# A change to a kernel

A Trainium2 kernel in raw Bass for eight cores. Each change is traced through the code before it is run; then its result is given, and at the end why.

## The inputs

From the reference program:

~~~python
kernel_name = 'mk_seq_postln_d1_jaxref_4096_18357c'
def setup_inputs(seed: int = 0):
    np.random.seed(seed)
    _w = jnp.asarray
    def _L0_attn_setup():
        import jax, jax.numpy as jnp
        import numpy as np
        NUM_HEADS = 32
        NUM_KV_HEADS = 8
        HEAD_DIM = 128
        HIDDEN = 4096
        BLOCK_SIZE = 16
        NUM_BLOCKS = 512
        BLOCKS_PER_REQ = 256
        B, S = (1, 2048)
        ROPE_BASE = 10000.0
        def _rope_cos_sin(seq_len, dim, dtype):
            inv_freq = 1.0 / ROPE_BASE ** (jnp.arange(0, dim, 2, dtype=jnp.float32) / dim)
            t = jnp.arange(seq_len, dtype=jnp.float32)
            freqs = jnp.outer(t, inv_freq)
            emb = jnp.concatenate([freqs, freqs], -1)
            return (jnp.cos(emb).astype(dtype), jnp.sin(emb).astype(dtype))
        def _rotate_half(x):
            d = x.shape[-1] // 2
            return jnp.concatenate([-x[..., d:], x[..., :d]], axis=-1)
        key = jax.random.key(seed)
        ks = jax.random.split(key, 6)
        sc = 0.02
        return {'hidden_states': jax.random.normal(ks[0], (B, S, HIDDEN), jnp.float32), 'k_cache': jax.random.normal(ks[1], (NUM_BLOCKS, NUM_KV_HEADS, BLOCK_SIZE, HEAD_DIM), jnp.float32), 'v_cache': jax.random.normal(ks[2], (NUM_BLOCKS, NUM_KV_HEADS, BLOCK_SIZE, HEAD_DIM), jnp.float32), 'Wq': jax.random.normal(ks[3], (HIDDEN, HIDDEN), jnp.float32) * sc, 'Wo': jax.random.normal(ks[4], (HIDDEN, HIDDEN), jnp.float32) * sc, 'block_table': jax.random.randint(ks[5], (BLOCKS_PER_REQ,), 0, NUM_BLOCKS, jnp.int32)}
    _L0_attn_in = _L0_attn_setup()
    def _L0_ffn_setup():
        import jax, jax.numpy as jnp
        import numpy as np
        UNITS = 4096
        INPUT_SIZE = 4096
        COMPRESSED = INPUT_SIZE * UNITS // 8
        key = jax.random.key(seed)
        k1, k2 = jax.random.split(key)
        x = jax.random.normal(k1, (2, 4096, INPUT_SIZE), dtype=jnp.float32)
        kernel = jax.random.randint(k2, (COMPRESSED,), -1, 2, dtype=jnp.int32).astype(jnp.int8)
        return {'x': x, 'kernel': kernel}
    _L0_ffn_in = _L0_ffn_setup()
    _d = {
        "L0_attn_hidden_states": _L0_attn_in["hidden_states"],
        "L0_attn_k_cache": _L0_attn_in["k_cache"],
        "L0_attn_v_cache": _L0_attn_in["v_cache"],
        "L0_attn_Wq": _L0_attn_in["Wq"],
        "L0_attn_Wo": _L0_attn_in["Wo"],
        "L0_attn_block_table": _L0_attn_in["block_table"],
        "L0_ffn_kernel": _L0_ffn_in["kernel"],
    }
    _x0 = _d["L0_attn_hidden_states"]
    _d["L0_attn_hidden_states"] = jax.random.normal(jax.random.fold_in(jax.random.key(seed), 1), (4, 4096, 4096), dtype=_x0.dtype)
    del _x0
    return _d
~~~

## The kernel

This version passes the check below.

~~~python
import contextlib
import numpy as np
import ml_dtypes
import concourse.bass as bass
import concourse.mybir as mybir
from concourse.bass import IndirectOffsetOnAxis
from concourse.bass_utils import run_bass_kernel_spmd
F32 = mybir.dt.float32
BF16 = mybir.dt.bfloat16
I32 = mybir.dt.int32
I8 = mybir.dt.int8
AF = mybir.ActivationFunctionType
ALU = mybir.AluOpType
NCORES = 8
T = 2048
D = 4096
G = 4
TG = T // G
NRT = TG // 128
NH = 32
HD = 128
NKV = 8
NBLK, BS, NSEL = 512, 16, 256
SCALE = float(np.float32(1.0) / np.float32(np.sqrt(np.float32(128.0))))
CSHIFT = 10.0
EPS = 1e-5
SEQ = 4096
NPAIR = 2 * NKV
NU = 32
_NC_CACHE = None
def _host_tables(core):
    inv_freq = (np.float32(1.0) /
                np.power(np.float32(10000.0),
                         np.arange(0, HD, 2, dtype=np.float32) / np.float32(HD)))
    t = np.arange(SEQ, dtype=np.float32)
    freqs = np.outer(t, inv_freq).astype(np.float32)
    emb = np.concatenate([freqs, freqs], -1)
    cos = np.cos(emb).astype(np.float32)
    sin = np.sin(emb).astype(np.float32)
    off = (core % 2) * T
    return (np.ascontiguousarray(cos[off:off + T].T).astype(ml_dtypes.bfloat16),
            np.ascontiguousarray(sin[off:off + T].T).astype(ml_dtypes.bfloat16))
def _prot():
    p = np.zeros((128, 128), dtype=np.float32)
    for s in range(64):
        p[s, s + 64] = 1.0
    for s in range(64, 128):
        p[s, s - 64] = -1.0
    return p.astype(ml_dtypes.bfloat16)
class _Mem:
    pass
SEMS = (
    "d_const", "d_gather", "d_gstore", "d_vr", "d_x0", "d_x", "d_wq", "d_wo",
    "d_wt0", "d_wt1", "d_wt2", "d_wt3", "d_wtst",
    "d_cs", "d_xt", "d_js0", "d_js1", "d_kv0", "d_kv1", "d_col0", "d_col1",
    "d_z", "d_row", "d_x1b", "d_fk",
    "p_q", "p_rot", "p_s", "p_ctx", "p_sum", "p_bc", "p_o", "p_f",
    "a_q", "a_e", "a_bc", "a_std",
    "v_mul", "v_qt", "v_acc", "v_ctx", "v_rec", "v_nrm", "v_o", "v_ln", "v_var", "v_row",
    "v_f",
    "g_acc",
)
def sync_program(e, m):
    e.dma_start(out=m.onec[:, :], in_=m.ones_col).then_inc(m.d_const, 16)
    e.dma_start(out=m.oner[:, :], in_=m.ones_row).then_inc(m.d_const, 16)
    e.dma_start(out=m.prot[:, :], in_=m.prot_c).then_inc(m.d_const, 16)
    e.dma_start(out=m.konst[:, :], in_=m.konst_c).then_inc(m.d_const, 16)
    e.dma_start(out=m.idx[:, :], in_=m.bt_in.rearrange("(b p) -> p b", p=128),
                allow_slow_non_contiguous=True).then_inc(m.d_const, 16)
    slab_g3 = m.slab[:, :].rearrange("p (h rd) -> p h rd", rd=BS * HD)
    n = 0
    for dst in (m.kg, m.vgo):
        for b in range(2):
            n += 1
            e.wait_ge(m.d_gather, 16 * n)
            e.dma_start(
                out=dst[:, b * 128:(b + 1) * 128, :, :].rearrange("h i r d -> i h (r d)"),
                in_=slab_g3).then_inc(m.d_gstore, 16)
    e.wait_ge(m.d_gstore, 64)
    for hk in range(NKV):
        e.dma_start(out=m.vg[hk, :, :, :],
                    in_=m.vgo[hk, :, :, :].rearrange("(c a) r d -> (a r) c d", a=8)
                    ).then_inc(m.d_vr, 16)
    def build_wT(w16, wTs, obw, first):
        def store(dc):
            s = dc % 4
            e.wait_ge(m.d_wt[s], 16 * ((first + dc) // 4 + 1))
            e.dma_start(out=wTs[:, :, dc, :].rearrange("ob p o -> p ob o"),
                        in_=m.slab[:, s * 4096:(s + 1) * 4096].rearrange(
                            "p (ob o) -> p ob o", o=obw)).then_inc(m.d_wtst, 16)
        for dc in range(32):
            s = dc % 4
            if dc >= 4:
                e.wait_ge(m.d_wtst, 16 * (first + dc - 1))
            e.dma_start(out=m.slab[:, s * 4096:(s + 1) * 4096],
                        in_=w16[:, dc * 128:(dc + 1) * 128], transpose=True
                        ).then_inc(m.d_wt[s], 16)
            if dc >= 1:
                store(dc - 1)
        store(31)
    e.wait_ge(m.d_wq, 64)
    build_wT(m.wq16, m.wqTs, 128, 0)
    for g in range(G):
        if g:
            e.wait_ge(m.v_row, 4 * g)
        e.dma_start(out=m.cosg[:, :], in_=m.cos_in[:, g * TG:(g + 1) * TG]
                    ).then_inc(m.d_cs, 16)
        e.dma_start(out=m.sing[:, :], in_=m.sin_in[:, g * TG:(g + 1) * TG]
                    ).then_inc(m.d_cs, 16)
        if g == 0:
            e.wait_ge(m.d_x0, 16)
        else:
            e.wait_ge(m.d_x, 48)
        for dc in range(32):
            e.dma_start(out=m.xcar[:, dc * TG:(dc + 1) * TG],
                        in_=m.x16[g * TG:(g + 1) * TG, dc * 128:(dc + 1) * 128],
                        transpose=True).then_inc(m.d_xt, 16)
        for jblk in range(NH):
            par = jblk % 2
            if g == 0 and jblk == 0:
                e.wait_ge(m.d_wtst, 16 * 32)
            if jblk >= 2:
                e.wait_ge(m.p_q, g * NH + jblk - 1)
            e.dma_start(out=m.slab[:, par * 4096:(par + 1) * 4096].rearrange(
                            "p (dc j) -> p dc j", j=128),
                        in_=m.wqTs[jblk, :, :, :]).then_inc(m.d_js[par], 16)
        for hk in range(NKV):
            par = hk % 2
            base = par * 8192
            if hk >= 2:
                e.wait_ge(m.p_sum, g * NPAIR + 2 * (hk - 1))
            elif g == 0 and hk == 0:
                e.wait_ge(m.d_vr, 16 * NKV)
            e.dma_start(out=m.kvw[:, base:base + 4096],
                        in_=m.kg[hk, :, :, :].rearrange("i r d -> (i r) d"),
                        transpose=True).then_inc(m.d_kv[par], 16)
            e.dma_start(out=m.kvw[:, base + 4096:base + 8192],
                        in_=m.vg[hk, :, :, :].rearrange("p c d -> p (c d)")
                        ).then_inc(m.d_kv[par], 16)
        if g == 0:
            e.wait_ge(m.d_wo, 64)
            e.wait_ge(m.p_sum, NPAIR)
            build_wT(m.wo16, m.woTs, 256, 32)
        for oblk in range(16):
            par = oblk % 2
            if oblk < 2:
                e.wait_ge(m.p_q, (g + 1) * NH)
                e.wait_ge(m.d_wtst, 16 * 64)
            else:
                e.wait_ge(m.p_o, g * 64 + (oblk - 1) * NRT)
            e.dma_start(out=m.slab[:, par * 8192:(par + 1) * 8192].rearrange(
                            "p (c o) -> p c o", o=256),
                        in_=m.woTs[oblk, :, :, :]).then_inc(m.d_col[par], 16)
        for rt in range(NRT):
            k = g * NRT + rt
            rows = slice(g * TG + rt * 128, g * TG + (rt + 1) * 128)
            if rt == 0:
                e.wait_ge(m.v_o, (g + 1) * 64)
            else:
                e.wait_ge(m.d_row, 16 * k)
                e.wait_ge(m.d_x1b, 16 * k)
            e.dma_start(out=m.z[:, :], in_=m.x_in[rows, :]).then_inc(m.d_z, 16)
            e.wait_ge(m.v_row, k + 1)
            e.dma_start(out=m.x1f[rows, :], in_=m.z[:, :]).then_inc(m.d_row, 16)
    e.wait_ge(m.d_x1b, 16 * 16)
    e.wait_ge(m.d_row, 16 * 16)
    for g in range(G):
        if g:
            e.wait_ge(m.p_f, g * NRT * 2)
        for ic in range(32):
            e.dma_start(out=m.xcar[:, ic * TG:(ic + 1) * TG],
                        in_=m.x1b[g * TG:(g + 1) * TG, ic * 128:(ic + 1) * 128],
                        transpose=True).then_inc(m.d_xt, 16)
        for rt in range(NRT):
            k = g * NRT + rt
            rows = slice(g * TG + rt * 128, g * TG + (rt + 1) * 128)
            e.wait_ge(m.d_row, 16 * (16 + k))
            e.dma_start(out=m.z[:, :], in_=m.x1f[rows, :]).then_inc(m.d_z, 16)
            e.wait_ge(m.v_row, 16 + k + 1)
            e.dma_start(out=m.y_out[rows, :], in_=m.z[:, :]).then_inc(m.d_row, 16)
    e.wait_ge(m.d_const, 16 * 5)
    e.wait_ge(m.d_x, 16 * 3)
    e.wait_ge(m.d_wq, 16 * 4)
    e.wait_ge(m.d_wo, 16 * 4)
    e.wait_ge(m.d_cs, 16 * 2 * G)
    e.wait_ge(m.d_xt, 16 * 32 * 2 * G)
    e.wait_ge(m.d_x1b, 16 * 16)
    e.wait_ge(m.d_fk, 16 * 4)
    e.wait_ge(m.d_row, 16 * 32)
def gpsimd_program(e, m):
    e.dma_start(out=m.x16[0:TG, :], in_=m.x_in[0:TG, :]).then_inc(m.d_x0, 16)
    for i in range(4):
        e.dma_start(out=m.wq16[i * 1024:(i + 1) * 1024, :],
                    in_=m.wq_in[i * 1024:(i + 1) * 1024, :]).then_inc(m.d_wq, 16)
    for i in range(1, G):
        e.dma_start(out=m.x16[i * TG:(i + 1) * TG, :], in_=m.x_in[i * TG:(i + 1) * TG, :]
                    ).then_inc(m.d_x, 16)
    e.wait_ge(m.d_const, 16 * 5)
    n = 0
    for src in (m.kc_in, m.vc_in):
        for b in range(2):
            if n:
                e.wait_ge(m.d_gstore, 16 * n)
            n += 1
            e.indirect_dma_start(m.slab[:, :], None,
                                 src.rearrange("b h r d -> b (h r d)"),
                                 IndirectOffsetOnAxis(m.idx[:, b:b + 1], 0)
                                 ).then_inc(m.d_gather, 16)
    e.wait_ge(m.d_wq, 64)
    for i in range(4):
        e.dma_start(out=m.wo16[i * 1024:(i + 1) * 1024, :],
                    in_=m.wo_in[i * 1024:(i + 1) * 1024, :]).then_inc(m.d_wo, 16)
    for g in range(G):
        for pr in range(NPAIR):
            n = g * NPAIR + pr
            for j in range(3, NU, 4):
                u = n * NU + j
                eb = m.ebuf[:, 3 * 1024:4 * 1024]
                e.wait_ge(m.a_e, u + 1)
                if j == 3:
                    if n:
                        e.wait_ge(m.p_sum, n)
                    e.tensor_copy(m.accg[:, :], eb).then_inc(m.g_acc, 1)
                else:
                    e.wait_ge(m.g_acc, u // 4)
                    e.tensor_add(m.accg[:, :], m.accg[:, :], eb).then_inc(m.g_acc, 1)
        for rt in range(NRT):
            rows = slice(g * TG + rt * 128, g * TG + (rt + 1) * 128)
            e.wait_ge(m.v_row, g * NRT + rt + 1)
            e.dma_start(out=m.x1b[rows, :], in_=m.z[:, :]).then_inc(m.d_x1b, 16)
    for c in range(4):
        e.dma_start(out=m.kvw[:, c * 4096:(c + 1) * 4096],
                    in_=m.fk_in[c * 128:(c + 1) * 128, :]).then_inc(m.d_fk, 16)
def tensor_program(e, m):
    PA = m.PA
    def broadcast_sums(n):
        e.wait_ge(m.v_rec, n)
        e.matmul(PA[:, 3072:3584], m.oner[:, :], m.recip[0:1, 0:512], start=True, stop=True)
        e.matmul(PA[:, 3584:4096], m.oner[:, :], m.recip[0:1, 512:1024], start=True,
                 stop=True).then_inc(m.p_bc, 1)
    for g in range(G):
        if g:
            e.wait_ge(m.v_row, 4 * g)
        else:
            e.wait_ge(m.d_const, 16 * 5)
        e.wait_ge(m.d_xt, 16 * 32 * (g + 1))
        for jblk in range(NH):
            q = g * NH + jblk
            par = jblk % 2
            js = m.slab[:, par * 4096:(par + 1) * 4096]
            qp = PA[:, par * TG:(par + 1) * TG]
            e.wait_ge(m.d_js[par], 16 * (q // 2 + 1))
            if jblk >= 2:
                e.wait_ge(m.a_q, q - 1)
            for dc in range(31):
                e.matmul(qp, js[:, dc * 128:(dc + 1) * 128], m.xcar[:, dc * TG:(dc + 1) * TG],
                         start=(dc == 0), stop=False)
            e.matmul(qp, js[:, 31 * 128:32 * 128], m.xcar[:, 31 * TG:32 * TG],
                     start=False, stop=True).then_inc(m.p_q, 1)
            e.wait_ge(m.a_q, q + 1)
            if jblk >= 2:
                e.wait_ge(m.v_mul, q - 1)
            e.matmul(PA[:, 2048 + par * TG:2048 + (par + 1) * TG], m.prot[:, :],
                     m.qraw[:, par * TG:(par + 1) * TG], start=True, stop=True
                     ).then_inc(m.p_rot, 1)
        e.wait_ge(m.v_qt, (g + 1) * NH)
        for pr in range(NPAIR):
            n = g * NPAIR + pr
            hk = pr // 2
            h0 = 2 * pr
            kbase = (hk % 2) * 8192
            if pr % 2 == 0:
                e.wait_ge(m.d_kv[hk % 2], 32 * (g * 4 + hk // 2 + 1))
            def scores(j):
                u = n * NU + j
                kchunk = m.kvw[:, kbase + j * 128:kbase + (j + 1) * 128]
                s0 = (j % 2) * 1024
                if u >= 2:
                    e.wait_ge(m.a_e, u - 1)
                e.matmul(PA[:, s0:s0 + TG], kchunk, m.qTar[:, h0 * TG:(h0 + 1) * TG],
                         start=True, stop=True)
                e.matmul(PA[:, s0 + TG:s0 + 2 * TG], kchunk,
                         m.qTar[:, (h0 + 1) * TG:(h0 + 2) * TG], start=True, stop=True
                         ).then_inc(m.p_s, 1)
            scores(0)
            for j in range(NU):
                u = n * NU + j
                if j + 1 < NU:
                    scores(j + 1)
                if j == 4 and pr:
                    broadcast_sums(n)
                eb = m.ebuf[:, (j % 4) * 1024:(j % 4 + 1) * 1024]
                vchunk = m.kvw[:, kbase + 4096 + j * 128:kbase + 4096 + (j + 1) * 128]
                e.wait_ge(m.a_e, u + 1)
                if j == 0 and n:
                    e.wait_ge(m.v_ctx, n)
                e.matmul(PA[:, 2048:2048 + TG], vchunk, eb[:, 0:TG], start=(j == 0),
                         stop=(j == 31))
                e.matmul(PA[:, 2048 + TG:2048 + 2 * TG], vchunk, eb[:, TG:2 * TG],
                         start=(j == 0), stop=(j == 31)).then_inc(m.p_ctx, 1)
            e.wait_ge(m.v_acc, 24 * (n + 1))
            e.wait_ge(m.g_acc, 8 * (n + 1))
            if n:
                e.wait_ge(m.a_bc, n)
            for half in range(2):
                o = half * 512
                tail = PA[0:1, 3072 + o:3072 + o + 512]
                e.matmul(tail, m.onec[:, :], m.acc[:, o:o + 512], start=True, stop=False)
                e.matmul(tail, m.onec[:, :], m.acc[:, 1024 + o:1024 + o + 512], start=False,
                         stop=False)
                if half == 0:
                    e.matmul(tail, m.onec[:, :], m.accg[:, o:o + 512], start=False, stop=True)
                else:
                    e.matmul(tail, m.onec[:, :], m.accg[:, o:o + 512], start=False, stop=True
                             ).then_inc(m.p_sum, 1)
        broadcast_sums((g + 1) * NPAIR)
        e.wait_ge(m.v_nrm, (g + 1) * NPAIR)
        for oblk in range(16):
            par = oblk % 2
            e.wait_ge(m.d_col[par], 16 * (g * 8 + oblk // 2 + 1))
            for rt in range(NRT):
                t = g * 64 + oblk * NRT + rt
                slot = t % 8
                pt = PA[:, slot * 512:slot * 512 + 256]
                if oblk * NRT + rt >= 8:
                    e.wait_ge(m.v_o, t - 7)
                for c in range(31):
                    e.matmul(pt, m.xcar[:, c * TG + rt * 128:c * TG + (rt + 1) * 128],
                             m.slab[:, par * 8192 + c * 256:par * 8192 + (c + 1) * 256],
                             start=(c == 0), stop=False)
                e.matmul(pt, m.xcar[:, 31 * TG + rt * 128:31 * TG + (rt + 1) * 128],
                         m.slab[:, par * 8192 + 31 * 256:par * 8192 + 32 * 256],
                         start=False, stop=True).then_inc(m.p_o, 1)
    e.wait_ge(m.v_row, 16)
    e.wait_ge(m.d_fk, 16 * 4)
    for g in range(G):
        e.wait_ge(m.d_xt, 16 * 32 * (G + g + 1))
        for rt in range(NRT):
            for half in range(2):
                k = (g * NRT + rt) * 2 + half
                pb = half * 2048
                if k >= 2:
                    e.wait_ge(m.v_f, k - 1)
                for ic in range(32):
                    for nn in range(4):
                        mm = e.matmul(
                            PA[:, pb + nn * 512:pb + (nn + 1) * 512],
                            m.xcar[:, ic * TG + rt * 128:ic * TG + (rt + 1) * 128],
                            m.kvw[:, (ic % 4) * 4096 + pb + nn * 512:
                                  (ic % 4) * 4096 + pb + (nn + 1) * 512],
                            start=(ic == 0), stop=(ic == 31))
                mm.then_inc(m.p_f, 1)
def scalar_program(e, m):
    PA = m.PA
    def copy_broadcast(n):
        e.wait_ge(m.p_bc, n)
        e.copy(m.z[:, 0:1024], PA[:, 3072:4096]).then_inc(m.a_bc, 1)
    def deviation(k):
        e.wait_ge(m.v_var, k + 1)
        e.activation(m.stdv[:, :], m.varv[:, :], AF.Sqrt, m.konst[:, 1:2], 1.0 / D
                     ).then_inc(m.a_std, 1)
    e.wait_ge(m.d_const, 16 * 5)
    for g in range(G):
        for jblk in range(NH):
            q = g * NH + jblk
            par = jblk % 2
            e.wait_ge(m.p_q, q + 1)
            if jblk >= 2:
                e.wait_ge(m.p_rot, q - 1)
                e.wait_ge(m.v_mul, q - 1)
            e.copy(m.qraw[:, par * TG:(par + 1) * TG], PA[:, par * TG:(par + 1) * TG]
                   ).then_inc(m.a_q, 1)
        if g:
            e.wait_ge(m.d_x1b, 16 * 4 * g)
            e.wait_ge(m.d_row, 16 * 4 * g)
        e.wait_ge(m.v_qt, (g + 1) * NH)
        for pr in range(NPAIR):
            n = g * NPAIR + pr
            for j in range(NU):
                u = n * NU + j
                if j == 4 and pr:
                    copy_broadcast(n)
                e.wait_ge(m.p_s, u + 1)
                if u >= 4:
                    e.wait_ge(m.p_ctx, u - 3)
                    if j % 4 == 3:
                        e.wait_ge(m.g_acc, u // 4)
                    else:
                        e.wait_ge(m.v_acc, 3 * (u // 4 - 1) + j % 4 + 1)
                s0 = (j % 2) * 1024
                e.activation(m.ebuf[:, (j % 4) * 1024:(j % 4 + 1) * 1024],
                             PA[:, s0:s0 + 1024], AF.Exp, m.konst[:, 0:1], SCALE
                             ).then_inc(m.a_e, 1)
        copy_broadcast((g + 1) * NPAIR)
        for rt in range(NRT):
            deviation(g * NRT + rt)
    for k in range(16, 32):
        deviation(k)
def vector_program(e, m):
    PA = m.PA
    ln = 0
    def normalize(n):
        h0 = 2 * ((n - 1) % NPAIR)
        e.wait_ge(m.p_sum, n)
        e.reciprocal(m.recip[:, :], PA[0:1, 3072:4096]).then_inc(m.v_rec, 1)
        e.wait_ge(m.a_bc, n)
        e.wait_ge(m.v_ctx, n)
        e.tensor_mul(m.xcar[:, h0 * TG:(h0 + 1) * TG], m.xcar[:, h0 * TG:(h0 + 1) * TG],
                     m.z[:, 0:TG])
        e.tensor_mul(m.xcar[:, (h0 + 1) * TG:(h0 + 2) * TG],
                     m.xcar[:, (h0 + 1) * TG:(h0 + 2) * TG], m.z[:, TG:2 * TG]
                     ).then_inc(m.v_nrm, 1)
    def layer_norm(k, junk):
        nonlocal ln
        e.wait_ge(m.v_ln, ln)
        e.tensor_scalar_mul(m.mean[:, :], m.mean[:, :], 1.0 / D).then_inc(m.v_ln, 1)
        ln += 1
        e.wait_ge(m.v_ln, ln)
        e.tensor_scalar(m.z[:, :], m.z[:, :], m.mean[:, 0:1], None, op0=ALU.subtract
                        ).then_inc(m.v_ln, 1)
        ln += 1
        e.wait_ge(m.v_ln, ln)
        e.scalar_tensor_tensor(junk, m.z[:, :], 1.0, m.z[:, :], ALU.mult, ALU.mult,
                               accum_out=m.varv[:, :]).then_inc(m.v_var, 1)
        e.wait_ge(m.a_std, k + 1)
        e.reciprocal(m.rstd[:, :], m.stdv[:, :]).then_inc(m.v_ln, 1)
        ln += 1
        e.wait_ge(m.v_ln, ln)
        e.tensor_scalar(m.z[:, :], m.z[:, :], m.rstd[:, 0:1], None, op0=ALU.mult
                        ).then_inc(m.v_row, 1)
    for g in range(G):
        if g:
            e.wait_ge(m.d_x1b, 16 * 4 * g)
            e.wait_ge(m.d_row, 16 * 4 * g)
        e.wait_ge(m.d_cs, 32 * (g + 1))
        for jblk in range(NH):
            q = g * NH + jblk
            par = jblk % 2
            rp = PA[:, 2048 + par * TG:2048 + (par + 1) * TG]
            t0 = m.z[:, par * TG:(par + 1) * TG]
            t1 = m.z[:, 1024 + par * TG:1024 + (par + 1) * TG]
            e.wait_ge(m.p_rot, q + 1)
            if q >= 2:
                e.wait_ge(m.v_qt, q - 1)
            e.tensor_mul(t1, rp, m.sing[:, :])
            e.wait_ge(m.a_q, q + 1)
            e.tensor_mul(t0, m.qraw[:, par * TG:(par + 1) * TG], m.cosg[:, :]
                         ).then_inc(m.v_mul, 1)
            e.wait_ge(m.v_mul, q + 1)
            e.tensor_add(m.qTar[:, jblk * TG:(jblk + 1) * TG], t0, t1).then_inc(m.v_qt, 1)
        for pr in range(NPAIR):
            n = g * NPAIR + pr
            h0 = 2 * pr
            for j in range(NU):
                if j == 4 and pr:
                    normalize(n)
                if j % 4 == 3:
                    continue
                u = n * NU + j
                v = 3 * (u // 4) + j % 4
                eb = m.ebuf[:, (j % 4) * 1024:(j % 4 + 1) * 1024]
                acc = m.acc[:, 1024:2048] if j % 4 == 1 else m.acc[:, 0:1024]
                e.wait_ge(m.a_e, u + 1)
                if j < 2:
                    if n:
                        e.wait_ge(m.p_sum, n)
                    e.tensor_copy(acc, eb).then_inc(m.v_acc, 1)
                else:
                    e.wait_ge(m.v_acc, {0: v, 1: v - 2, 2: v - 1}[j % 4])
                    e.tensor_add(acc, acc, eb).then_inc(m.v_acc, 1)
            e.wait_ge(m.p_ctx, NU * (n + 1))
            if pr:
                e.wait_ge(m.v_nrm, n)
            e.tensor_copy(m.xcar[:, h0 * TG:(h0 + 1) * TG], PA[:, 2048:2048 + TG])
            e.tensor_copy(m.xcar[:, (h0 + 1) * TG:(h0 + 2) * TG],
                          PA[:, 2048 + TG:2048 + 2 * TG]).then_inc(m.v_ctx, 1)
        normalize((g + 1) * NPAIR)
        for t in range(64):
            oblk, rt = t // NRT, t % NRT
            k = g * 64 + t
            slot = k % 8
            e.wait_ge(m.p_o, k + 1)
            e.tensor_copy(m.attnb[:, rt * D + oblk * 256:rt * D + (oblk + 1) * 256],
                          PA[:, slot * 512:slot * 512 + 256]).then_inc(m.v_o, 1)
        e.wait_ge(m.v_o, (g + 1) * 64)
        for rt in range(NRT):
            k = g * NRT + rt
            e.wait_ge(m.d_z, 16 * (k + 1))
            e.scalar_tensor_tensor(m.z[:, :], m.z[:, :], 1.0, m.attnb[:, rt * D:(rt + 1) * D],
                                   ALU.mult, ALU.add, accum_out=m.mean[:, :]
                                   ).then_inc(m.v_ln, 1)
            ln += 1
            layer_norm(k, m.attnb[:, rt * D:(rt + 1) * D])
    for k in range(16):
        e.wait_ge(m.d_z, 16 * (16 + k + 1))
        for half in range(2):
            pb = half * 2048
            e.wait_ge(m.p_f, 2 * k + half + 1)
            e.scalar_tensor_tensor(m.z[:, pb:pb + 2048], m.z[:, pb:pb + 2048], 1.0,
                                   PA[:, pb:pb + 2048], ALU.mult, ALU.add,
                                   accum_out=(m.mean, m.var2)[half][:, :]
                                   ).then_inc(m.v_f, 1)
        e.wait_ge(m.v_f, 2 * k + 2)
        e.tensor_add(m.mean[:, :], m.mean[:, :], m.var2[:, :]).then_inc(m.v_ln, 1)
        ln += 1
        layer_norm(16 + k, m.attnb[:, 0:D])
def build_nc():
    nc = bass.Bass("TRN2", target_bir_lowering=False)
    m = _Mem()
    def dram(name, shape, dtype, kind="Internal"):
        return nc.dram_tensor(name, shape, dtype, kind=kind).ap()
    m.x_in = dram("x_in", [T, D], F32, "ExternalInput")
    m.wq_in = dram("wq_in", [D, D], F32, "ExternalInput")
    m.wo_in = dram("wo_in", [D, D], F32, "ExternalInput")
    m.kc_in = dram("kc_in", [NBLK, NKV, BS, HD], F32, "ExternalInput")
    m.vc_in = dram("vc_in", [NBLK, NKV, BS, HD], F32, "ExternalInput")
    m.bt_in = dram("bt_in", [NSEL], I32, "ExternalInput")
    m.fk_in = dram("fk_in", [512, D], I8, "ExternalInput")
    m.cos_in = dram("cos_in", [HD, T], BF16, "ExternalInput")
    m.sin_in = dram("sin_in", [HD, T], BF16, "ExternalInput")
    m.y_out = dram("y_out", [T, D], F32, "ExternalOutput")
    m.x16 = dram("x16_s", [T, D], BF16)
    m.wq16 = dram("wq16_s", [D, D], BF16)
    m.wo16 = dram("wo16_s", [D, D], BF16)
    m.wqTs = dram("wqT_s", [32, 128, 32, 128], BF16)
    m.woTs = dram("woT_s", [16, 128, 32, 256], BF16)
    m.kg = dram("kg_s", [NKV, NSEL, BS, HD], BF16)
    m.vgo = dram("vgo_s", [NKV, NSEL, BS, HD], BF16)
    m.vg = dram("vg_s", [NKV, 128, 32, HD], BF16)
    m.x1f = dram("x1f_s", [T, D], F32)
    m.x1b = dram("x1b_s", [T, D], BF16)
    m.ones_col = nc.inline_tensor(np.ones((128, 1), dtype=np.float32), name="ones_col").ap()
    m.ones_row = nc.inline_tensor(np.ones((1, 128), dtype=np.float32), name="ones_row").ap()
    m.prot_c = nc.inline_tensor(_prot(), name="prot_c").ap()
    m.konst_c = nc.inline_tensor(
        np.tile(np.array([[-CSHIFT, EPS, 0.0, 0.0]], dtype=np.float32), (128, 1)),
        name="konst_c").ap()
    sbt = nc.alloc_sbuf_tensor
    m.qTar = sbt("qTar", [128, NH * TG], BF16)
    m.xcar = sbt("xcar", [128, 32 * TG], BF16)
    m.kvw = sbt("kvw", [128, 16384], BF16)
    m.slab = sbt("slab", [128, 16384], BF16)
    m.ebuf = sbt("ebuf", [128, 4 * 1024], BF16)
    m.acc = sbt("acc", [128, 2 * 1024], F32)
    m.accg = sbt("accg", [128, 1024], F32)
    m.attnb = sbt("attnb", [128, NRT * D], BF16)
    m.z = sbt("z", [128, D], F32)
    m.qraw = sbt("qraw", [128, 2 * TG], BF16)
    m.cosg = sbt("cosg", [128, TG], BF16)
    m.sing = sbt("sing", [128, TG], BF16)
    m.idx = sbt("idx", [128, 2], I32)
    m.onec = sbt("onec", [128, 1], F32)
    m.oner = sbt("oner", [1, 128], F32)
    m.prot = sbt("prot", [128, 128], BF16)
    m.konst = sbt("konst", [128, 4], F32)
    m.recip = sbt("recip", [1, 1024], F32)
    m.mean = sbt("mean", [128, 1], F32)
    m.var2 = sbt("var2", [128, 1], F32)
    m.varv = sbt("varv", [128, 1], F32)
    m.stdv = sbt("stdv", [128, 1], F32)
    m.rstd = sbt("rstd", [128, 1], F32)
    m.PA = nc.alloc_psum_tensor("PA", [128, 4096], F32)
    with contextlib.ExitStack() as es:
        s = {name: es.enter_context(nc.semaphore(name)) for name in SEMS}
        m.d_const, m.d_gather, m.d_gstore, m.d_vr = (
            s["d_const"], s["d_gather"], s["d_gstore"], s["d_vr"])
        m.d_x0, m.d_x, m.d_wq, m.d_wo = s["d_x0"], s["d_x"], s["d_wq"], s["d_wo"]
        m.d_wt = [s["d_wt0"], s["d_wt1"], s["d_wt2"], s["d_wt3"]]
        m.d_wtst, m.d_cs, m.d_xt = s["d_wtst"], s["d_cs"], s["d_xt"]
        m.d_js = [s["d_js0"], s["d_js1"]]
        m.d_kv = [s["d_kv0"], s["d_kv1"]]
        m.d_col = [s["d_col0"], s["d_col1"]]
        m.d_z, m.d_row, m.d_x1b, m.d_fk = s["d_z"], s["d_row"], s["d_x1b"], s["d_fk"]
        m.p_q, m.p_rot, m.p_s, m.p_ctx = s["p_q"], s["p_rot"], s["p_s"], s["p_ctx"]
        m.p_sum, m.p_bc, m.p_o, m.p_f = s["p_sum"], s["p_bc"], s["p_o"], s["p_f"]
        m.a_q, m.a_e, m.a_bc, m.a_std = s["a_q"], s["a_e"], s["a_bc"], s["a_std"]
        m.v_mul, m.v_qt, m.v_acc, m.v_ctx = s["v_mul"], s["v_qt"], s["v_acc"], s["v_ctx"]
        m.v_rec, m.v_nrm, m.v_o, m.v_ln = s["v_rec"], s["v_nrm"], s["v_o"], s["v_ln"]
        m.v_var, m.v_row, m.v_f, m.g_acc = s["v_var"], s["v_row"], s["v_f"], s["g_acc"]
        with nc.Block() as block:
            @block.sync
            def _(e):
                sync_program(e, m)
            @block.gpsimd
            def _(e):
                gpsimd_program(e, m)
            @block.tensor
            def _(e):
                tensor_program(e, m)
            @block.vector
            def _(e):
                vector_program(e, m)
            @block.scalar
            def _(e):
                scalar_program(e, m)
    return nc
def _get_nc():
    global _NC_CACHE
    if _NC_CACHE is None:
        _NC_CACHE = build_nc()
    return _NC_CACHE
def kernel(L0_attn_hidden_states, L0_attn_k_cache, L0_attn_v_cache,
           L0_attn_Wq, L0_attn_Wo, L0_attn_block_table, L0_ffn_kernel):
    x = np.ascontiguousarray(np.asarray(L0_attn_hidden_states, dtype=np.float32)
                             .reshape(16384, D))
    wq = np.ascontiguousarray(np.asarray(L0_attn_Wq, dtype=np.float32))
    wo = np.ascontiguousarray(np.asarray(L0_attn_Wo, dtype=np.float32))
    kc = np.ascontiguousarray(np.asarray(L0_attn_k_cache, dtype=np.float32))
    vc = np.ascontiguousarray(np.asarray(L0_attn_v_cache, dtype=np.float32))
    bt = np.ascontiguousarray(np.asarray(L0_attn_block_table, dtype=np.int32))
    fk = np.ascontiguousarray(np.asarray(L0_ffn_kernel, dtype=np.int8).reshape(512, D))
    nc = _get_nc()
    in_maps = []
    for c in range(NCORES):
        cosT, sinT = _host_tables(c)
        in_maps.append({
            "x_in": np.ascontiguousarray(x[c * T:(c + 1) * T]),
            "wq_in": wq, "wo_in": wo, "kc_in": kc, "vc_in": vc,
            "bt_in": bt, "fk_in": fk,
            "cos_in": cosT, "sin_in": sinT,
        })
    res = run_bass_kernel_spmd(nc, in_maps, core_ids=list(range(NCORES)))
    out = np.concatenate([np.asarray(r["y_out"]) for r in res.results], axis=0)
    return out.reshape(4, 4096, 4096)
if __name__ == "__main__":
    build_nc()
    print("build ok")
~~~

## The check

Each version is built for the chip and then run in the instruction-level simulator with its race detector on. The run must end, and the outputs must be finite and agree with the reference within bounds. A version can fail by a data race, a semaphore race, a deadlock, NaN or inf, wrong values, a read of memory that it has not written, or a refusal by the build. The simulator fills memory that was never written with NaN and refuses most reads of bytes that still belong to an earlier tile.

## Change 1, to the kernel above

~~~diff
--- before.py
+++ after.py
@@ -47,17 +47,30 @@
     for s in range(64, 128):
         p[s, s - 64] = -1.0
     return p.astype(ml_dtypes.bfloat16)
+def _x_item(g, i):
+    return i if g == 0 else 76 + 12 * (g - 1) + i
+def _wq_item(j):
+    return 4 + j
+def _k_item(g, hk):
+    if g:
+        return 80 + 12 * (g - 1) + hk
+    return 36 if hk == 0 else 32 + 5 * hk
+def _wo_item(j):
+    return 38 + 5 * (j // 4) + j % 4 - (1 if j >= 28 else 0)
+_K_ITEMS = frozenset(_k_item(g, hk) for g in range(G) for hk in range(NKV))
+def _rows_staged(k):
+    return sum(1 for i in range(k % 4, k + 1, 4) if i not in _K_ITEMS)
 class _Mem:
     pass
 SEMS = (
-    "d_const", "d_gather", "d_gstore", "d_vr", "d_x0", "d_x", "d_wq", "d_wo",
-    "d_wt0", "d_wt1", "d_wt2", "d_wt3", "d_wtst",
+    "d_const", "d_stg0", "d_stg1", "d_stg2", "d_stg3", "d_tr0", "d_tr1", "d_tr2", "d_tr3",
+    "d_kst0", "d_kst1", "d_wtst",
     "d_cs", "d_xt", "d_js0", "d_js1", "d_kv0", "d_kv1", "d_col0", "d_col1",
     "d_z", "d_row", "d_x1b", "d_fk",
     "p_q", "p_rot", "p_s", "p_ctx", "p_sum", "p_bc", "p_o", "p_f",
     "a_q", "a_e", "a_bc", "a_std",
     "v_mul", "v_qt", "v_acc", "v_ctx", "v_rec", "v_nrm", "v_o", "v_ln", "v_var", "v_row",
-    "v_f",
+    "v_f", "v_idx",
     "g_acc",
 )
 def sync_program(e, m):
@@ -67,39 +80,27 @@
     e.dma_start(out=m.konst[:, :], in_=m.konst_c).then_inc(m.d_const, 16)
     e.dma_start(out=m.idx[:, :], in_=m.bt_in.rearrange("(b p) -> p b", p=128),
                 allow_slow_non_contiguous=True).then_inc(m.d_const, 16)
-    slab_g3 = m.slab[:, :].rearrange("p (h rd) -> p h rd", rd=BS * HD)
-    n = 0
-    for dst in (m.kg, m.vgo):
-        for b in range(2):
-            n += 1
-            e.wait_ge(m.d_gather, 16 * n)
-            e.dma_start(
-                out=dst[:, b * 128:(b + 1) * 128, :, :].rearrange("h i r d -> i h (r d)"),
-                in_=slab_g3).then_inc(m.d_gstore, 16)
-    e.wait_ge(m.d_gstore, 64)
-    for hk in range(NKV):
-        e.dma_start(out=m.vg[hk, :, :, :],
-                    in_=m.vgo[hk, :, :, :].rearrange("(c a) r d -> (a r) c d", a=8)
-                    ).then_inc(m.d_vr, 16)
-    def build_wT(w16, wTs, obw, first):
-        def store(dc):
-            s = dc % 4
-            e.wait_ge(m.d_wt[s], 16 * ((first + dc) // 4 + 1))
-            e.dma_start(out=wTs[:, :, dc, :].rearrange("ob p o -> p ob o"),
-                        in_=m.slab[:, s * 4096:(s + 1) * 4096].rearrange(
-                            "p (ob o) -> p ob o", o=obw)).then_inc(m.d_wtst, 16)
-        for dc in range(32):
-            s = dc % 4
-            if dc >= 4:
-                e.wait_ge(m.d_wtst, 16 * (first + dc - 1))
-            e.dma_start(out=m.slab[:, s * 4096:(s + 1) * 4096],
-                        in_=w16[:, dc * 128:(dc + 1) * 128], transpose=True
-                        ).then_inc(m.d_wt[s], 16)
-            if dc >= 1:
-                store(dc - 1)
-        store(31)
-    e.wait_ge(m.d_wq, 64)
-    build_wT(m.wq16, m.wqTs, 128, 0)
+    def quarter(k):
+        return m.attnb[:, (k % 4) * 4096:(k % 4 + 1) * 4096]
+    def store_wq(j):
+        k = _wq_item(j)
+        e.wait_ge(m.d_tr[k % 4], 16 * (k // 4 + 1))
+        e.dma_start(out=m.wqTs[j, :, :, :].rearrange("p c j -> p (c j)"),
+                    in_=m.slab[:, (j % 2) * 4096:(j % 2 + 1) * 4096]).then_inc(m.d_wtst, 16)
+    def store_wo(j):
+        k = _wo_item(j)
+        e.wait_ge(m.d_tr[k % 4], 16 * (k // 4 + 1))
+        e.dma_start(out=m.woTs[j, :, :, :].rearrange("p c o -> p (c o)"),
+                    in_=m.slab[:, (j % 4) * 4096:(j % 4 + 1) * 4096]).then_inc(m.d_wtst, 16)
+    def load_k(g, hk):
+        k = _k_item(g, hk)
+        n = g * NKV + hk
+        base = (hk % 2) * 8192
+        e.wait_ge(m.d_kst[n % 2], 32 * (n // 2 + 1))
+        if n >= 2:
+            e.wait_ge(m.p_sum, 2 * (n - 1))
+        e.dma_start(out=m.kvw[:, base:base + 4096].rearrange("p (c q) -> p c q", q=128),
+                    in_=quarter(k), transpose=True).then_inc(m.d_tr[k % 4], 16)
     for g in range(G):
         if g:
             e.wait_ge(m.v_row, 4 * g)
@@ -107,40 +108,51 @@
                     ).then_inc(m.d_cs, 16)
         e.dma_start(out=m.sing[:, :], in_=m.sin_in[:, g * TG:(g + 1) * TG]
                     ).then_inc(m.d_cs, 16)
-        if g == 0:
-            e.wait_ge(m.d_x0, 16)
-        else:
-            e.wait_ge(m.d_x, 48)
-        for dc in range(32):
-            e.dma_start(out=m.xcar[:, dc * TG:(dc + 1) * TG],
-                        in_=m.x16[g * TG:(g + 1) * TG, dc * 128:(dc + 1) * 128],
-                        transpose=True).then_inc(m.d_xt, 16)
+        for i in range(NRT):
+            k = _x_item(g, i)
+            e.wait_ge(m.d_stg[k % 4], 16 * _rows_staged(k))
+            e.dma_start(out=m.xcar[:, :].rearrange("p (c t) -> p c t", t=TG)[
+                            :, :, i * 128:(i + 1) * 128],
+                        in_=quarter(k), transpose=True).then_inc(m.d_tr[k % 4], 16)
         for jblk in range(NH):
             par = jblk % 2
-            if g == 0 and jblk == 0:
-                e.wait_ge(m.d_wtst, 16 * 32)
+            js = m.slab[:, par * 4096:(par + 1) * 4096]
             if jblk >= 2:
                 e.wait_ge(m.p_q, g * NH + jblk - 1)
-            e.dma_start(out=m.slab[:, par * 4096:(par + 1) * 4096].rearrange(
-                            "p (dc j) -> p dc j", j=128),
-                        in_=m.wqTs[jblk, :, :, :]).then_inc(m.d_js[par], 16)
+            if g == 0:
+                k = _wq_item(jblk)
+                e.wait_ge(m.d_stg[k % 4], 16 * _rows_staged(k))
+                if jblk >= 2:
+                    e.wait_ge(m.d_wtst, 16 * (jblk - 1))
+                e.dma_start(out=js.rearrange("p (dc j) -> p dc j", j=128), in_=quarter(k),
+                            transpose=True).then_inc(m.d_tr[k % 4], 16)
+                if jblk:
+                    store_wq(jblk - 1)
+            else:
+                e.dma_start(out=js.rearrange("p (dc j) -> p dc j", j=128),
+                            in_=m.wqTs[jblk, :, :, :]).then_inc(m.d_js[par], 16)
+        if g == 0:
+            store_wq(NH - 1)
+        load_k(g, 0)
         for hk in range(NKV):
-            par = hk % 2
-            base = par * 8192
-            if hk >= 2:
-                e.wait_ge(m.p_sum, g * NPAIR + 2 * (hk - 1))
-            elif g == 0 and hk == 0:
-                e.wait_ge(m.d_vr, 16 * NKV)
-            e.dma_start(out=m.kvw[:, base:base + 4096],
-                        in_=m.kg[hk, :, :, :].rearrange("i r d -> (i r) d"),
-                        transpose=True).then_inc(m.d_kv[par], 16)
-            e.dma_start(out=m.kvw[:, base + 4096:base + 8192],
-                        in_=m.vg[hk, :, :, :].rearrange("p c d -> p (c d)")
-                        ).then_inc(m.d_kv[par], 16)
+            if hk + 1 < NKV:
+                load_k(g, hk + 1)
+            if g == 0:
+                for j in range(4 * hk, 4 * hk + 4):
+                    k = _wo_item(j)
+                    e.wait_ge(m.d_stg[k % 4], 16 * _rows_staged(k))
+                    if j < 2:
+                        e.wait_ge(m.p_q, NH)
+                        e.wait_ge(m.d_wtst, 16 * NH)
+                    elif j >= 4:
+                        e.wait_ge(m.d_wtst, 16 * (NH + j - 3))
+                    e.dma_start(out=m.slab[:, (j % 4) * 4096:(j % 4 + 1) * 4096].rearrange(
+                                    "p (c o) -> p c o", o=128),
+                                in_=quarter(k), transpose=True).then_inc(m.d_tr[k % 4], 16)
+                    if j:
+                        store_wo(j - 1)
         if g == 0:
-            e.wait_ge(m.d_wo, 64)
-            e.wait_ge(m.p_sum, NPAIR)
-            build_wT(m.wo16, m.woTs, 256, 32)
+            store_wo(31)
         for oblk in range(16):
             par = oblk % 2
             if oblk < 2:
@@ -148,9 +160,10 @@
                 e.wait_ge(m.d_wtst, 16 * 64)
             else:
                 e.wait_ge(m.p_o, g * 64 + (oblk - 1) * NRT)
-            e.dma_start(out=m.slab[:, par * 8192:(par + 1) * 8192].rearrange(
-                            "p (c o) -> p c o", o=256),
-                        in_=m.woTs[oblk, :, :, :]).then_inc(m.d_col[par], 16)
+            for h in range(2):
+                e.dma_start(out=m.slab[:, par * 8192 + h * 4096:par * 8192 + (h + 1) * 4096],
+                            in_=m.woTs[2 * oblk + h, :, :, :].rearrange("p c o -> p (c o)")
+                            ).then_inc(m.d_col[par], 16)
         for rt in range(NRT):
             k = g * NRT + rt
             rows = slice(g * TG + rt * 128, g * TG + (rt + 1) * 128)
@@ -179,41 +192,56 @@
             e.wait_ge(m.v_row, 16 + k + 1)
             e.dma_start(out=m.y_out[rows, :], in_=m.z[:, :]).then_inc(m.d_row, 16)
     e.wait_ge(m.d_const, 16 * 5)
-    e.wait_ge(m.d_x, 16 * 3)
-    e.wait_ge(m.d_wq, 16 * 4)
-    e.wait_ge(m.d_wo, 16 * 4)
     e.wait_ge(m.d_cs, 16 * 2 * G)
-    e.wait_ge(m.d_xt, 16 * 32 * 2 * G)
+    e.wait_ge(m.d_xt, 16 * 32 * G)
     e.wait_ge(m.d_x1b, 16 * 16)
     e.wait_ge(m.d_fk, 16 * 4)
     e.wait_ge(m.d_row, 16 * 32)
 def gpsimd_program(e, m):
-    e.dma_start(out=m.x16[0:TG, :], in_=m.x_in[0:TG, :]).then_inc(m.d_x0, 16)
-    for i in range(4):
-        e.dma_start(out=m.wq16[i * 1024:(i + 1) * 1024, :],
-                    in_=m.wq_in[i * 1024:(i + 1) * 1024, :]).then_inc(m.d_wq, 16)
-    for i in range(1, G):
-        e.dma_start(out=m.x16[i * TG:(i + 1) * TG, :], in_=m.x_in[i * TG:(i + 1) * TG, :]
-                    ).then_inc(m.d_x, 16)
-    e.wait_ge(m.d_const, 16 * 5)
-    n = 0
-    for src in (m.kc_in, m.vc_in):
+    def stage(k, src):
+        if k >= 4:
+            e.wait_ge(m.d_tr[k % 4], 16 * (k // 4))
+        e.dma_start(out=m.attnb[:, (k % 4) * 4096:(k % 4 + 1) * 4096], in_=src
+                    ).then_inc(m.d_stg[k % 4], 16)
+    def gather_kv(g, hk):
+        k = _k_item(g, hk)
+        n = g * NKV + hk
+        base = (hk % 2) * 8192 + 4096
+        e.wait_ge(m.d_tr[k % 4], 16 * (k // 4))
         for b in range(2):
-            if n:
-                e.wait_ge(m.d_gstore, 16 * n)
-            n += 1
-            e.indirect_dma_start(m.slab[:, :], None,
-                                 src.rearrange("b h r d -> b (h r d)"),
-                                 IndirectOffsetOnAxis(m.idx[:, b:b + 1], 0)
-                                 ).then_inc(m.d_gather, 16)
-    e.wait_ge(m.d_wq, 64)
-    for i in range(4):
-        e.dma_start(out=m.wo16[i * 1024:(i + 1) * 1024, :],
-                    in_=m.wo_in[i * 1024:(i + 1) * 1024, :]).then_inc(m.d_wo, 16)
+            o = (k % 4) * 4096 + b * 2048
+            e.indirect_dma_start(m.attnb[:, o:o + 2048], None,
+                                 m.kc_in.rearrange("b h r d -> (b h) (r d)"),
+                                 IndirectOffsetOnAxis(m.idxh[:, b * 8 + hk:b * 8 + hk + 1], 0)
+                                 ).then_inc(m.d_kst[n % 2], 16)
+        for b in range(2):
+            o = base + b * 2048
+            e.indirect_dma_start(m.kvw[:, o:o + 2048], None,
+                                 m.vc_in.rearrange("b h r d -> (b h) (r d)"),
+                                 IndirectOffsetOnAxis(m.idxh[:, b * 8 + hk:b * 8 + hk + 1], 0)
+                                 ).then_inc(m.d_kv[n % 2], 16)
     for g in range(G):
+        if g:
+            e.wait_ge(m.v_row, 4 * g)
+            e.wait_ge(m.d_x1b, 16 * 4 * g)
+        for i in range(NRT):
+            stage(_x_item(g, i), m.x_in[g * TG + i * 128:g * TG + (i + 1) * 128, :])
+        if g == 0:
+            for j in range(NH):
+                stage(_wq_item(j), m.wq_in[j * 128:(j + 1) * 128, :])
+            e.wait_ge(m.v_idx, 16)
+        gather_kv(g, 0)
         for pr in range(NPAIR):
             n = g * NPAIR + pr
+            if pr == 0:
+                gather_kv(g, 1)
             for j in range(3, NU, 4):
+                if j == 7 and pr % 2 == 0:
+                    if 0 < pr < NPAIR - 2:
+                        gather_kv(g, pr // 2 + 1)
+                    if g == 0:
+                        for w in range(2 * pr, 2 * pr + 4):
+                            stage(_wo_item(w), m.wo_in[w * 128:(w + 1) * 128, :])
                 u = n * NU + j
                 eb = m.ebuf[:, 3 * 1024:4 * 1024]
                 e.wait_ge(m.a_e, u + 1)
@@ -243,13 +271,19 @@
             e.wait_ge(m.v_row, 4 * g)
         else:
             e.wait_ge(m.d_const, 16 * 5)
-        e.wait_ge(m.d_xt, 16 * 32 * (g + 1))
+        for i in range(NRT):
+            k = _x_item(g, i)
+            e.wait_ge(m.d_tr[k % 4], 16 * (k // 4 + 1))
         for jblk in range(NH):
             q = g * NH + jblk
             par = jblk % 2
             js = m.slab[:, par * 4096:(par + 1) * 4096]
             qp = PA[:, par * TG:(par + 1) * TG]
-            e.wait_ge(m.d_js[par], 16 * (q // 2 + 1))
+            if g == 0:
+                k = _wq_item(jblk)
+                e.wait_ge(m.d_tr[k % 4], 16 * (k // 4 + 1))
+            else:
+                e.wait_ge(m.d_js[par], 16 * (q // 2 - 15))
             if jblk >= 2:
                 e.wait_ge(m.a_q, q - 1)
             for dc in range(31):
@@ -270,6 +304,8 @@
             h0 = 2 * pr
             kbase = (hk % 2) * 8192
             if pr % 2 == 0:
+                k = _k_item(g, hk)
+                e.wait_ge(m.d_tr[k % 4], 16 * (k // 4 + 1))
                 e.wait_ge(m.d_kv[hk % 2], 32 * (g * 4 + hk // 2 + 1))
             def scores(j):
                 u = n * NU + j
@@ -317,7 +353,8 @@
         e.wait_ge(m.v_nrm, (g + 1) * NPAIR)
         for oblk in range(16):
             par = oblk % 2
-            e.wait_ge(m.d_col[par], 16 * (g * 8 + oblk // 2 + 1))
+            cs = m.slab[:, par * 8192:(par + 1) * 8192].rearrange("p (h c o) -> p c h o", h=2, o=128)
+            e.wait_ge(m.d_col[par], 32 * (g * 8 + oblk // 2 + 1))
             for rt in range(NRT):
                 t = g * 64 + oblk * NRT + rt
                 slot = t % 8
@@ -326,15 +363,15 @@
                     e.wait_ge(m.v_o, t - 7)
                 for c in range(31):
                     e.matmul(pt, m.xcar[:, c * TG + rt * 128:c * TG + (rt + 1) * 128],
-                             m.slab[:, par * 8192 + c * 256:par * 8192 + (c + 1) * 256],
+                             cs[:, c, :, :],
                              start=(c == 0), stop=False)
                 e.matmul(pt, m.xcar[:, 31 * TG + rt * 128:31 * TG + (rt + 1) * 128],
-                         m.slab[:, par * 8192 + 31 * 256:par * 8192 + 32 * 256],
+                         cs[:, 31, :, :],
                          start=False, stop=True).then_inc(m.p_o, 1)
     e.wait_ge(m.v_row, 16)
     e.wait_ge(m.d_fk, 16 * 4)
     for g in range(G):
-        e.wait_ge(m.d_xt, 16 * 32 * (G + g + 1))
+        e.wait_ge(m.d_xt, 16 * 32 * (g + 1))
         for rt in range(NRT):
             for half in range(2):
                 k = (g * NRT + rt) * 2 + half
@@ -428,6 +465,11 @@
         e.wait_ge(m.v_ln, ln)
         e.tensor_scalar(m.z[:, :], m.z[:, :], m.rstd[:, 0:1], None, op0=ALU.mult
                         ).then_inc(m.v_row, 1)
+    e.wait_ge(m.d_const, 16 * 5)
+    for b in range(2):
+        for hk in range(NKV):
+            e.tensor_scalar(m.idxh[:, b * 8 + hk:b * 8 + hk + 1], m.idx[:, b:b + 1], 8, hk,
+                            op0=ALU.mult, op1=ALU.add).then_inc(m.v_idx, 1)
     for g in range(G):
         if g:
             e.wait_ge(m.d_x1b, 16 * 4 * g)
@@ -519,14 +561,8 @@
     m.cos_in = dram("cos_in", [HD, T], BF16, "ExternalInput")
     m.sin_in = dram("sin_in", [HD, T], BF16, "ExternalInput")
     m.y_out = dram("y_out", [T, D], F32, "ExternalOutput")
-    m.x16 = dram("x16_s", [T, D], BF16)
-    m.wq16 = dram("wq16_s", [D, D], BF16)
-    m.wo16 = dram("wo16_s", [D, D], BF16)
     m.wqTs = dram("wqT_s", [32, 128, 32, 128], BF16)
-    m.woTs = dram("woT_s", [16, 128, 32, 256], BF16)
-    m.kg = dram("kg_s", [NKV, NSEL, BS, HD], BF16)
-    m.vgo = dram("vgo_s", [NKV, NSEL, BS, HD], BF16)
-    m.vg = dram("vg_s", [NKV, 128, 32, HD], BF16)
+    m.woTs = dram("woT_s", [32, 128, 32, 128], BF16)
     m.x1f = dram("x1f_s", [T, D], F32)
     m.x1b = dram("x1b_s", [T, D], BF16)
     m.ones_col = nc.inline_tensor(np.ones((128, 1), dtype=np.float32), name="ones_col").ap()
@@ -549,6 +585,7 @@
     m.cosg = sbt("cosg", [128, TG], BF16)
     m.sing = sbt("sing", [128, TG], BF16)
     m.idx = sbt("idx", [128, 2], I32)
+    m.idxh = sbt("idxh", [128, 16], I32)
     m.onec = sbt("onec", [128, 1], F32)
     m.oner = sbt("oner", [1, 128], F32)
     m.prot = sbt("prot", [128, 128], BF16)
@@ -562,10 +599,10 @@
     m.PA = nc.alloc_psum_tensor("PA", [128, 4096], F32)
     with contextlib.ExitStack() as es:
         s = {name: es.enter_context(nc.semaphore(name)) for name in SEMS}
-        m.d_const, m.d_gather, m.d_gstore, m.d_vr = (
-            s["d_const"], s["d_gather"], s["d_gstore"], s["d_vr"])
-        m.d_x0, m.d_x, m.d_wq, m.d_wo = s["d_x0"], s["d_x"], s["d_wq"], s["d_wo"]
-        m.d_wt = [s["d_wt0"], s["d_wt1"], s["d_wt2"], s["d_wt3"]]
+        m.d_const, m.v_idx = s["d_const"], s["v_idx"]
+        m.d_stg = [s["d_stg0"], s["d_stg1"], s["d_stg2"], s["d_stg3"]]
+        m.d_tr = [s["d_tr0"], s["d_tr1"], s["d_tr2"], s["d_tr3"]]
+        m.d_kst = [s["d_kst0"], s["d_kst1"]]
         m.d_wtst, m.d_cs, m.d_xt = s["d_wtst"], s["d_cs"], s["d_xt"]
         m.d_js = [s["d_js0"], s["d_js1"]]
         m.d_kv = [s["d_kv0"], s["d_kv1"]]
~~~

### Trace

1. The diff, in order.
- Helpers `_x_item`, `_wq_item`, `_k_item`, `_wo_item` and `_rows_staged` number the tiles that pass through four quarters of `attnb`.
- `SEMS` drops the cast, gather and `d_wt` names. It adds `d_stg0..3`, `d_tr0..3`, `d_kst0..1` and `v_idx`.
- Sync: DRAM staging is removed. Transposes now go from `attnb` quarters to `xcar`, `slab` and `kvw`, with stores to `wqTs` and `woTs` on `d_wtst`. Column loads become two DMAs on `d_col`.
- GpSimd: casting loads and indirect gathers fill `attnb`, and V gathers fill `kvw`.
- Tensor: waits move to `d_tr`, the `d_js` and `d_xt` counts shift, and `cs` is a 3-D moving operand.
- Vector: sixteen `tensor_scalar` ops fill `idxh`.
- Build: DRAM scratch is removed, `woTs` is reshaped, and `idxh` adds 64 bytes.

2. Are the item numbers dense and in queue order?
- For g=0, x is 0..3, wq is 4..35, and K is 36, 37, 42, 47, 52, 57, 62, 67.
- wo 0..3 are 38..41, wo 4..7 are 43..46, wo 24..27 are 68..71, and wo 28..31 are 73..76 minus 1, so 72..75.
- g=1 has x at 76..79 and K at 80..87. g=3 ends at 111.
- GpSimd issues 36, then 37 at `pr == 0`, then 38..41 at j=7. At pr=2 it issues 42 then 43..46, at pr=12 67 then 68..71, and at pr=14 only 72..75. Sync transposes in the same order, so the numbering closes.

3. Staging counts. `stage` increments `d_stg[k % 4]`, and K items do not, which `_rows_staged` subtracts. Item 40 (quarter 0) counts 0,4,...,40, eleven items less item 36, giving 10, and ten stages have incremented `d_stg[0]`. Item k+4 is staged only after `d_tr[k % 4]` reaches `16 * (k // 4 + 1)`, so one DMA per `d_stg` semaphore is in flight. The same argument makes each `d_tr` wait exact, since transpose k+4 needs stage k+4, which needs transpose k complete.

4. Are the layouts right?
- Taking the transpose as `out[p,c,q] = in[q, c*128+p]`, `wqTs[j,p,c,o]` is Wq[j*128+o, c*128+p], as before.
- x lands at `c*TG + i*128 + t`, as before.
- K chunk c = b*16+r holds key (b,q), row r. V chunk b*16+r has partition q with the same key and row. The softmax sum has no mask, so a shared permutation is harmless.
- For wo, half h of block oblk is rows `(2*oblk+h)*128`, and `cs[:, c, :, :]` reads 128 columns from each half, 256 in all. Values close under that transpose meaning.

5. Operand legality. The transposes are two-byte, issued from SP, write SBUF, have 128 partitions and start at multiples of 8192 bytes or, for `xcar`, 256 bytes. All are 32-byte aligned. The Trainium skill's DMA page puts plain transposes on HWDGE and casts on GpSimd, and both are followed. Whether the builder takes the 3-D output with an SBUF source is not shown by the printed lines. `idxh` values reach at most 511*8+7 = 4095, exact in fp32. The writer waits `d_const` 80 and the gather waits `v_idx` 16, so the indices are written first.

6. K and V buffers.
- `load_k(0,2)` waits `p_sum` 2, so pairs 0 and 1 are finished with that half.
- The V gather for hk=2 comes at pr=2, j=7, after GpSimd waited `p_sum` 2 at j=3, so the half is free.
- `gather_kv(g,1)` for g>0 follows `v_row` 4g.
- `d_kst[n % 2]`: gather n+2 comes only after pairs that used K n, so the wait of 32 per use is exact. `d_kv` is exact the same way.

7. Deadlock? At pr=2 GpSimd staging item 46 needs item 42 transposed. That needs `p_sum` 2, already seen by GpSimd, and the gather already issued. Item 42 itself needs 38 transposed, which needs `p_q` 32 and `d_wtst` 512, both reachable. Item 71 needs 67, whose `p_sum` 12 has already passed at pr=12. Item 75 needs 71, transposed in sync's hk=6 trip. No cycle.

8. `attnb` reuse. Vector writes it after `p_o`. That follows `d_col`, loads issued after `d_wtst` 1024, and for K the tensor waits on `d_tr`. For g>0 staging waits `v_row` 4g and `d_x1b`. Closed.

9. The wq stores on `d_wtst`. Before transpose jblk the wait is `16 * (jblk - 1)`. Stores issued by then are 0..jblk-2, that is jblk-1 of them. At jblk=2 the wait is 16 with one store issued, and at jblk=31 it is 480 with thirty issued. Every issued increment is required, so no subset can meet it.

10. The wo stores on the same semaphore. Does `elif j >= 4: e.wait_ge(m.d_wtst, 16 * (NH + j - 3))` have the same property? `if j: store_wo(j - 1)` follows transpose j, so before transpose 4 the issued stores are 0, 1 and 2.
- The total issued is 35 stores, 560 increments. The wait asks for 16*33 = 528. The 32 wq stores are complete by j=0, giving 512, so 16 of the 48 further increments suffice.
- They are meant to be store 0's; the count alone does not tell them from those of stores 1 and 2.
- At j=5 the wait is 544 with 36 stores issued, 576. At j=16 it is 16*45 = 720 with 47 issued, 752. At j=31 it is 16*60 = 960 with 62 issued, 992. Two stores more than the wait asks for are in flight every time.

11. Does something else order store 0 before transpose 4? `store_wo` waits only on `d_tr`, its own transpose. The `d_stg` wait shows item 43 staged, which depends on transpose 39, not on a store. `load_k(0,2)` waits `p_sum` 2 and `d_kst`, neither tied to `woTs`. At j=5..7 no `p_sum` wait intervenes, and elapsed time is not an ordering.

12. Does the shared SP queue save it? The Trainium skill's DMA page says completion is not FIFO per issuing engine, and that two DMAs in flight on one semaphore can let a threshold pass before the earlier has landed. So 528 by itself does not prove that store 0 finished reading `slab[:, 0:4096]`, which transpose 4 overwrites. The removed `build_wT` waited `16 * (first + dc - 1)` with exactly that many stores issued, so the new count is looser than the one it replaces.

13. Remaining places. `d_col` takes two DMAs per block and the wait is 32 per use, with the next same-parity pair held by `p_o`: exact. `d_js` at q=32 waits 16: exact. `d_xt` restarts at 512 per FFN group, gated by `p_f`: exact. `d_wtst` 1024 counts all 64 stores.

14. Weighing. Layout, item order, progress and the other semaphores close. The fault likely met first is the `d_wtst` wait from wo j=4 on, which by count alone increments of three different stores can meet; it would be present on every schedule as an ambiguity. The lesser risk is the builder's view of the SBUF-source transpose. The forecast is a semaphore race report on `d_wtst`.

Verdict before the run: it fails with a semaphore race (chance of passing: 20 in 100).

### Result

The version passed the check. It also gave the right result on a Trainium2 chip.

## Why change 1 passed

A near version deadlocked:

~~~text
DeadlockException: Deadlock detected!
simulate(): machine quiescent with 5 timeline(s) still parked — deadlock:
  Core 0: PL waits for SP, SP waits for PL.
  Core 0: PL is stuck at I-1281 (EventSemaphore, just before kernel.py:211): d_tr1 (Sem106) is 144 and must be >= 160. SP I-252 (DmaTransposeAnt, kernel.py:100) would add 16, but comes 1 instruction after I-251, where SP is stuck; 18 more instructions would add to it.
  Core 0: SP is stuck at I-251 (EventSemaphore, just before kernel.py:100): d_kst1 (Sem110) is 0 and must be >= 32. PL I-1283 (DMACopy, kernel.py:211) would add 16, but comes 2 instructions after I-1281, where PL is stuck; 31 more instructions would add to it.
[cut]
~~~

From that version to this one:

~~~diff
--- before.py
+++ after.py
@@ -53,7 +53,9 @@
     return 4 + j
 def _k_item(g, hk):
-    return 36 + 5 * hk if g == 0 else 80 + 12 * (g - 1) + hk
+    if g:
+        return 80 + 12 * (g - 1) + hk
+    return 36 if hk == 0 else 32 + 5 * hk
 def _wo_item(j):
-    return 36 + 5 * (j // 4) + 1 + j % 4
+    return 38 + 5 * (j // 4) + j % 4 - (1 if j >= 28 else 0)
 _K_ITEMS = frozenset(_k_item(g, hk) for g in range(G) for hk in range(NKV))
 def _rows_staged(k):
~~~

The easiest break is the shared numbering of four `attnb` quarters: item k may be filled only after item k-4 is transposed, so numbers must follow issue order on both engines.

GpSimd issues `gather_kv(g, 1)` at `pr == 0`, before any wo tile, which it stages at `j == 7`. In the near version `36 + 5 * hk` made that gather item 41. Its wait on `d_tr1` was 16*(41//4) = 160, which needs item 37, then wo tile 0, not yet staged. `d_tr1` stood at 144. SP meanwhile waited in `load_k(0, 1)` for `d_kst1` 32, which only the blocked gathers add. That is the printed cycle.

`return 36 if hk == 0 else 32 + 5 * hk` makes it item 37, which needs 144: item 33, a wq tile already staged. `_wo_item` starts at 38, and `- (1 if j >= 28 else 0)` closes the gap at pr=14, where no K is gathered. These orders come from the code.

One count is looser: `16 * (NH + j - 3)` on `d_wtst` passes with two later stores outstanding. The checker did not report it; why is not printed. By the skill's DMA page the count alone does not prove the oldest store done. One right chip run does not prove it either.

The trace in hindsight. Step 14 went wrong as a forecast. The counts in step 10 are right: before wo transpose 4, 35 stores are issued and `e.wait_ge(m.d_wtst, 16 * (NH + j - 3))` asks for 33. Step 12 applied the DMA page's rule for completion on the chip to the count alone, and left out the `d_tr` wait in `store_wo`. Step 14 took it for granted that the checker reports every such wait. Nothing printed shows that it does. All these stores come from SP, and before each such wait `store_wo` has waited on `d_tr` for transpose j-2, which was issued after store j-4 on the same queue; that this kept the checker silent is likely, not shown. A lower confidence was due. The passing version still has this looser count.

Step 7 reached the right answer on progress, but skipped the place where the near version hung: the gather at `if pr == 0:`. It needed one line: item 37 waits for 16*(37//4) = 144, met by item 33. Step 2 had the order that supports this.

To carry over. When several producers share rotating slots under one item number, check that each item's predecessor in its slot is issued before it on both engines, above all where a prefetch runs ahead. Where a wait leaves later DMAs of the same queue outstanding on its semaphore, keep the chip rule apart from what the checker is known to report.
